# A change to a kernel

A Trainium2 kernel in raw Bass. Each change is traced through the code before it is run; then its result is given, and at the end why.

## The inputs

The reference program's inputs, by name, type and shape:

~~~text
x: float32 [16, 256, 512]
ctx_2048: float32 [16, 256, 512]
L0_xattn_ssm_kernel: float32 [32, 512]
L0_xattn_D: float32 [32]
L0_ffn_router_w: float32 [512, 8]
L0_ffn_Wa: float32 [8, 512, 128]
L0_ffn_Wb: float32 [8, 128, 512]
~~~

## The kernel

This version passes the check below. Lines that stand in the diff are not repeated here, as marked.

~~~python
from contextlib import ExitStack
import concourse.bass as bass
from concourse import mybir
F32 = mybir.dt.float32
F32R = mybir.dt.float32r
ALU = mybir.AluOpType
ACT = mybir.ActivationFunctionType
AX_X = mybir.AxisListType.X
P = 128
B = 16
HD = 8
H = 32
L = 512
NB = L // P
HALF = 2
BH = B // HALF
CH = HD * BH
REC = 36 * BH
D4 = 3 * CH
D0 = D4 + CH // 2
QREC = REC + 3 * BH
CREC = CH + 3 * BH
NREC = NB * HALF
G = 4
NG = H // G
T = G * P
E = 8
# ... lines 28 to 49 stand in the diff
        def sem(name):
            return ctx.enter_context(nc.semaphore(name))
        def bank(name):
# ... lines 53 to 121 stand in the diff
        s_e, s_eu = sem("expert_done"), sem("expert_used")
# ... lines 123 to 134 stand in the diff
                if not before(g, s, G):
                    sp.wait_ge(s_x2, head(g, s - G) + 1)
# ... lines 137 to 169 stand in the diff
                    if convs and not (last and s + 2 >= G):
# ... lines 171 to 180 stand in the diff
        @block.gpsimd
        def _(pool):
            def power(out, base, done):
                nc.gpsimd.tensor_tensor(out, base, minus_half[:, 0:1], ALU.pow).then_inc(done, 1)
            def prep(g, s):
                h = head(g, s)
                pool.wait_ge(s_c[s % 2], 16 * loads(g, s, 2))
                if not before(g, s, 1):
                    pool.wait_ge(s_cd, h)
                c = c_in[:, s % 2]
                nc.gpsimd.tensor_tensor(csum4[:], c[:, :, 0:32], c[:, :, 32:64], ALU.add).then_inc(s_cs, 1)
                pool.wait_ge(s_cs, 3 * h + 1)
                nc.gpsimd.tensor_tensor(csum2[:], csum4[:, :, 0:16], csum4[:, :, 16:32], ALU.add).then_inc(s_cs, 1)
                pool.wait_ge(s_cs, 3 * h + 2)
# ... lines 195 to 201 stand in the diff
                q = qs[:, s % 2]
                for d in (1, 2, 3):
                    nc.gpsimd.tensor_tensor(q[:, :, (d - 1) * CH:d * CH], q[:, :, D0:D0 + CH],
                                            q[:, :, D0 + d * BH:D0 + d * BH + CH], ALU.add).then_inc(s_qs, 1)
                nc.gpsimd.tensor_tensor(q[:, :, D4:D0], q[:, :, D0:D0 + 32], q[:, :, D0 + 32:D0 + 64], ALU.add)\
# ... lines 207 to 213 stand in the diff
                    pool.wait_ge(s_rt, ROUTE * (g - 1) + 1)
                power(rlen[:, i:i + 1], nn2[:, i:i + 1], s_rl)
            nc.gpsimd.memset(minus_half[:], -0.5).then_inc(s_half, 1)
            nc.gpsimd.memset(half[:], 0.5).then_inc(s_half, 1)
            nc.gpsimd.memset(comb_t[:].bitcast(F32), 0.0).then_inc(s_sel, 1)
# ... lines 219 to 225 stand in the diff
                    if (convs or s == 0) and not before(g, s, 1):
                        lengths(g, s - 1)
                    if convs and not (last and s == G - 1):
                        q_sums(g, s + 1)
            run(pool, group)
        @block.scalar
        def _(act):
            def q_out(g, s):
                h = head(g, s)
                act.wait_ge(s_qT, h + 1)
                if not before(g, s, 2):
                    act.wait_ge(s_wt, NB * (h - 1))
# ... lines 238 to 277 stand in the diff
        def _(pe):
            def transpose_blocks(out, block_of, done):
                for n in range(NB):
                    turned = pe.matmul(out[:, n * P:(n + 1) * P], block_of(n), ident, start=(n == 0),
                                       stop=(n == NB - 1), is_transpose=True, skip_group_check=True)
                turned.then_inc(done, 1)
            def turn_q(g, s):
                h = head(g, s)
                pe.wait_ge(s_qn, h + 1)
                if not before(g, s, 2):
                    pe.wait_ge(s_x2, h - 1)
                transpose_blocks(t_ps, lambda n: qn[:, n * P:(n + 1) * P], s_qT)
# ... lines 290 to 421 stand in the diff
                if r == 0:
                    dve.wait_ge(s_qs, NB * (h + 1))
                    if not before(g, s, 1):
                        dve.wait_ge(s_sum, SUMS * h)
                for f in range(HALF):
                    n = r * HALF + f
                    weighted = nc.vector.tensor_tensor(w[:, n, :], y_ps[r % 2][f][:, 0:REC], qs[:, s % 2, n, 0:REC], ALU.mult)
                weighted.then_inc(s_wt, 1)
            def sum_pairs(g, s):
                h = head(g, s)
                a = w[:, :, D0:REC]
                a2 = a.rearrange("p n (t c) -> p n t c", t=2)
                first = SUMS * h
                def add(out, in0, in1, after):
                    if after:
                        dve.wait_ge(s_sum, first + after)
# ... lines 438 to 453 stand in the diff
                h, i = head(g, s), s % G
                dve.wait_ge(s_att, h + 1)
                if not before(g, s, G):
# ... lines 457 to 482 stand in the diff
                def step(ins):
                    done[0] += 1
                    ins.then_inc(s_rt, 1)
                    dve.wait_ge(s_rt, first + done[0])
                dve.wait_ge(s_rt, first + 1)
                step(nc.vector.tensor_reduce(red[:, 0], lg[:, 0], AX_X, ALU.max))
                step(nc.vector.tensor_tensor(lg[:, 1], lg[:, 0], wide(red[:, 0]), ALU.subtract))
                step(nc.vector.scalar_tensor_tensor(lg[:, 2], lg[:, 1], 0.0, lower, ALU.is_ge, ALU.mult))
                step(nc.vector.tensor_reduce(red[:, 1], lg[:, 2], AX_X, ALU.max))
                step(nc.vector.tensor_tensor(lg[:, 3], lg[:, 2], wide(red[:, 1]), ALU.is_equal))
                step(nc.vector.scalar_tensor_tensor(lg[:, 4], lg[:, 3], -HUGE, lg[:, 1], ALU.mult, ALU.add))
                step(nc.vector.tensor_reduce(red[:, 2], lg[:, 4], AX_X, ALU.max))
                step(nc.vector.tensor_tensor(lg[:, 5], lg[:, 4], wide(red[:, 2]), ALU.is_equal))
                step(nc.vector.tensor_tensor(lg[:, 2], lg[:, 5], lower, ALU.mult))
# ... lines 497 to 554 stand in the diff
    import concourse.bacc as bacc
    from concourse.bass_utils import run_bass_kernel_spmd
    x_t = np.asarray(x).reshape(HALF, BH, H, HD, L).transpose(2, 0, 3, 1, 4).reshape(H, P, L)
    c = np.asarray(ctx_2048).reshape(HALF, BH, H, HD, NB, P)[..., ::-1].transpose(2, 5, 4, 0, 3, 1)
    c_t = np.concatenate([c, c[:, :, :, :, 0:3]], axis=4).reshape(H, P, NREC * CREC)
    consts = np.concatenate([np.eye(P, dtype=np.float32),
                             np.tile(np.arange(E, 0, -1, dtype=np.float32), (P, 1))], axis=1)
    select = np.zeros((40, E, P), np.float32)
    for e in range(E):
        select[e, e] = select[32 + e, e] = 1.0
    ins = {"x_t": x_t, "c_t": c_t, "taps": np.asarray(L0_xattn_ssm_kernel), "skip": np.asarray(L0_xattn_D).reshape(H, 1),
           "w_r": np.asarray(L0_ffn_router_w), "w_a": np.asarray(L0_ffn_Wa), "w_b": np.asarray(L0_ffn_Wb),
           "consts": consts, "select": select}
    nc = bacc.Bacc("TRN2", target_bir_lowering=False, num_devices=1)
    arrays, args = {}, []
    for name, a in ins.items():
        a = np.ascontiguousarray(a)
        arrays[f"in_{name}_dram"] = a
        args.append(nc.dram_tensor(f"in_{name}_dram", a.shape, mybir.dt.from_np(a.dtype), kind="ExternalInput").ap())
    args.append(nc.dram_tensor("out_dram", [H, P, L], F32, kind="ExternalOutput").ap())
    build(nc, *args)
    r = run_bass_kernel_spmd(nc, [arrays], core_ids=[0])
    got = np.asarray(r.results[0]["out_dram"]).reshape(H, HALF, HD, BH, L)
    return np.ascontiguousarray(got.transpose(1, 3, 0, 2, 4).reshape(B, H * HD, L))
~~~

## The check

Each version is built for the chip and then run in the instruction-level simulator with its race detector on. The run must end, and the outputs must be finite and agree with the reference within bounds. A version can fail by a data race, a semaphore race, a deadlock, NaN or inf, wrong values, a read of memory that it has not written, or a refusal by the build. The simulator fills memory that was never written with NaN and refuses most reads of bytes that still belong to an earlier tile.

## Change 1, to the kernel above

~~~diff
--- before.py
+++ after.py
@@ -28,22 +28,30 @@
 RANK = 128
 EPS = 1e-5
 HUGE = 3.0e38
-USES = E + G
 PAD = P + L
-STEPS = [[], [("T", 0)], [("T", 1)], [("T", 2)],
-         [("T", 3), ("L", 0)], [("R", 0)], [("S", 0)], [("S", 1), ("S", 2)],
-         [("S", 3)], [("S", 4)], [("S", 5)], [("S", 6), ("S", 7)],
-         [("O", 0)], [("O", 1)], [("O", 2)], [("O", 3)]]
+PARTS = [(0, 0), (0, 1), (1, 0)]
+TH = T // 2
+USES = 2 * (E + 2)
+STEPS = [[], [("T", 0), ("K", 0)], [("T", 1), ("K", 1)], [("T", 2)],
+         [("T", 3), ("L", 0)], [], [("R", 0)], [("S", 0), ("S", 1), ("S", 2)],
+         [("S", 3), ("S", 4), ("S", 5)], [("S", 6), ("S", 7), ("K", 2)], [("O", (0, 0)), ("K", 3)], [("O", (0, 1))],
+         [("O", (1, 0)), ("O", (1, 1))], [("S", 8), ("S", 9), ("S", 10)], [("S", 11), ("S", 12)],
+         [("S", 13), ("S", 14), ("S", 15)]]
+SPILL = [[("O", (2, 0))], [("O", (2, 1))], [("O", (3, 0))], [], [], [("O", (3, 1))]] + 10 * [[]]
 def head(g, s):
     return g * G + s
 def loads(g, s, ring):
     return g * (G // ring) + s // ring + 1
 def before(g, s, n):
     return isinstance(g, int) and head(g, s) < n
+def use_hidden(n):
+    return n // E * (E + 2) + n % E
+def use_output(i):
+    return i // 2 * (E + 2) + E + i % 2
 SUMS = 10
 ROUTE = 17
 def build(nc, x_t, c_t, taps, skip, w_r, w_a, w_b, consts, select, out_t):
-    padded = nc.dram_tensor("padded_taps", [H, PAD], F32, kind="Internal").ap()
+    padded = [nc.dram_tensor(f"padded_taps_{part}", [H, PAD], F32, kind="Internal").ap() for part in ("high", "low")]
     with ExitStack() as ctx:
         def sb(name, shape, dt=F32):
             return ctx.enter_context(nc.sbuf_tensor(name, shape, dt))
@@ -53,69 +61,75 @@
             return ctx.enter_context(nc.psum_tensor(name, [P, 512], F32))
         cst = sb("cst", [P, P + E])
         ident, preference = cst[:, 0:P], cst[:, P:P + E]
-        sel_f = sb("sel_f", [40, E, P])
         sel = sb("sel", [40, E, P], F32R)
         minus_half = sb("minus_half", [P, G])
-        wa = sb("wa", [P, NB, E, RANK])
+        wa = [sb(f"wa{k}", [P, NB, E, RANK], F32R) for k in range(2)]
         wb = sb("wb", [P, E, L])
-        wr = sb("wr", [P, NB, E])
-        kp = sb("kp", [H, PAD])
+        wr_f = sb("wr_f", [P, NB, E])
+        wr = [sb(f"wr{k}", [P, NB, E], F32R) for k in range(2)]
         skips = sb("skips", [H, 1])
         x_in = sb("x_in", [P, G, L])
         c_in = sb("c_in", [P, 2, NREC, CREC])
-        toep = sb("toep", [P, 2, L])
+        toep = [sb(f"toep{k}", [P, 2, L], F32R) for k in range(2)]
         csum4 = sb("csum4", [P, NREC, CH // 2])
         csum2 = sb("csum2", [P, NREC, CH // 4])
         half = sb("half", [P, NREC, BH])
         csum1 = sb("csum1", [P, NREC, BH])
         csum = sb("csum", [P, NREC, BH])
         cdiff = sb("cdiff", [P, NREC, CH])
-        pair = sb("pair", [P, 2, NREC, REC])
+        prod = sb("prod", [P, NREC, REC])
+        pair = [sb(f"pair{k}", [P, 2, NREC, REC], F32R) for k in range(2)]
+        kpp = [pair[k][0:H, 1].rearrange("p n c -> p (n c)")[:, 0:PAD] for k in range(2)]
         qn = sb("qn", [P, L])
         qs = sb("qs", [P, 2, NREC, QREC])
         w = sb("w", [P, NREC, REC])
-        u = sb("u", [P, NREC, CH])
         att = sb("att", [P, NREC, CH])
-        stat1 = sb("stat1", [P, 6])
-        mom1, mean1, dev1 = sb("mom1", [P, 2, 5]), sb("mean1", [P, 2]), sb("dev1", [P, 2])
+        kp = w[0:H].rearrange("p n c -> p (n c)")[:, 0:PAD]
+        junk = sb("junk", [P, L])
+        total1, nmean1, dev1 = sb("total1", [P, 2]), sb("nmean1", [P, 2]), sb("dev1", [P, 2])
         ve1 = sb("ve1", [P, 2])
         rstd1 = sb("rstd1", [P, 2])
         x2 = sb("x2", [P, G, L])
-        stat2 = sb("stat2", [P, 6])
-        mom2, mean2, dev2 = sb("mom2", [P, G, 5]), sb("mean2", [P, G]), sb("dev2", [P, G])
+        total2, nmean2, dev2 = sb("total2", [P, G]), sb("nmean2", [P, G]), sb("dev2", [P, G])
         ve2 = sb("ve2", [P, G])
         rstd2 = sb("rstd2", [P, G])
         nn = sb("nn", [P, G])
         nn2 = sb("nn2", [P, G])
         rlen = sb("rlen", [P, G])
         xn = sb("xn", [P, 2, L])
-        xn_t = sb("xn_t", [P, NB, T])
+        xn_t = [sb(f"xn_t{k}", [P, NB, T], F32R) for k in range(2)]
         res = sb("res", [P, G, L])
         lg = sb("lg", [P, 6, G, E])
         red = sb("red", [P, 6, G])
         ex = sb("ex", [P, G, E])
         comb = sb("comb", [P, G, E])
         comb_t = sb("comb_t", [40, T], F32R)
-        cw = sb("cw", [P, 2, T])
-        hs = sb("hs", [P, E, T])
+        cw = sb("cw", [P, 2, TH])
+        hs = sb("hs", [P, E, TH])
+        wa_f = hs[:].rearrange("p e t -> p (e t)")
+        sel_f = res[0:40].rearrange("p i l -> p (i l)")[:, 0:E * P]
         y_ps = [[bank(f"y{i}{f}") for f in range(HALF)] for i in range(2)]
         t_ps = bank("t_ps")
         m_ps = bank("m_ps")
         e_ps = [bank("e0"), bank("e1")]
         s_const, s_w, s_taps = sem("const_loaded"), sem("weights_loaded"), sem("taps_loaded")
-        s_pad0, s_padd, s_padw = sem("pad_zeroed"), sem("skip_added"), sem("padded_written")
+        s_pad0, s_padd, s_padw = sem("pad_zeroed"), sem("padded_steps"), sem("padded_written")
+        s_stage, s_wah, s_wal = sem("weights_staged"), sem("weights_high"), sem("weights_low")
+        s_wb = sem("output_weights_loaded")
         s_x = [sem(f"x_loaded{i}") for i in range(G)]
         s_c = [sem(f"c_loaded{i}") for i in range(2)]
         s_t = [sem(f"toep_loaded{i}") for i in range(2)]
         s_sel, s_selr, s_half = sem("comb_rows_zeroed"), sem("select_rounded"), sem("minus_half_ready")
-        s_bn, s_mo1, s_ve1, s_rstd1 = sem("stats1"), sem("meanvar1"), sem("var_eps1"), sem("rstd1_ready")
+        s_mo1, s_dev1, s_ve1, s_rstd1 = sem("mean_steps1"), sem("deviations1"), sem("var_eps1"), sem("rstd1_ready")
         s_cs, s_csum, s_cd, s_pair = sem("channel_sum_steps"), sem("channel_sum"), sem("channel_diff"), sem("pairs_ready")
+        s_prod, s_ph = sem("products"), sem("pairs_high")
         s_qn, s_qT, s_qev, s_qs = sem("q_normed"), sem("q_transposed"), sem("q_evacuated"), sem("q_sums")
         s_y, s_wt = sem("conv_done"), sem("weighted")
         s_sum, s_att = sem("sum_steps"), sem("att_transposed")
-        s_x2, s_bn2, s_mo2, s_ve2 = sem("x2_ready"), sem("stats2"), sem("meanvar2"), sem("var_eps2")
+        s_x2, s_mo2, s_dev2, s_ve2 = sem("x2_ready"), sem("mean_steps2"), sem("deviations2"), sem("var_eps2")
         s_rs2, s_nn0, s_nn, s_rl = sem("rstd2_ready"), sem("length_part"), sem("squared_length"), sem("rlength_ready")
-        s_res, s_xn, s_xT, s_xev = sem("residual_kept"), sem("xn_ready"), sem("xn_transposed"), sem("xn_evacuated")
+        s_res, s_xn, s_xT, s_xev = sem("residual_kept"), sem("xn_ready"), sem("xn_transposed"), sem("xn_high")
+        s_xlo = sem("xn_low")
         s_lg, s_rt, s_ex = sem("logits"), sem("routing_steps"), sem("exp_done")
         s_cT, s_cH, s_cL = sem("combine_transposed"), sem("combine_high"), sem("combine_low")
         s_cb, s_cc = sem("combine_spread"), sem("combine_copied")
@@ -123,12 +137,13 @@
         s_out = [sem(f"stored{i}") for i in range(G)]
         block = ctx.enter_context(nc.Block())
         def run(eng, group):
-            group(0, convs=True, experts=False, last=False)
-            group(1, convs=True, experts=True, last=False)
+            group(0, convs=True, experts=False, spill=False, last=False)
+            group(1, convs=True, experts=True, spill=False, last=False)
             with eng.Fori(2, NG - 1) as g:
-                group(g, convs=True, experts=True, last=False)
-            group(NG - 1, convs=True, experts=True, last=True)
-            group(NG, convs=False, experts=True, last=True)
+                group(g, convs=True, experts=True, spill=True, last=False)
+            group(NG - 1, convs=True, experts=True, spill=True, last=True)
+            group(NG, convs=False, experts=True, spill=True, last=True)
+            group(NG + 1, convs=False, experts=False, spill=True, last=True)
         @block.sync
         def _(sp):
             def load_x(g, s):
@@ -137,33 +152,40 @@
                 sp.dma_start(x_in[:, s % G, :], x_t[head(g, s)]).then_inc(s_x[s % G], 16)
             def load_c(g, s):
                 if not before(g, s, 2):
-                    sp.wait_ge(s_pair, 2 * (head(g, s) - 1))
+                    sp.wait_ge(s_prod, 2 * (head(g, s) - 1))
                 sp.dma_start(c_in[:, s % 2], c_t[head(g, s)].rearrange("p (n c) -> p n c", n=NREC))\
                     .then_inc(s_c[s % 2], 16)
             def load_toeplitz(g, s):
                 if not before(g, s, 2):
                     sp.wait_ge(s_y, NB * (head(g, s) - 1))
-                sp.dma_start(toep[:, s % 2, :], bass.AP(padded.tensor, head(g, s) * PAD + 1, [[1, P], [1, L]]))\
-                    .then_inc(s_t[s % 2], 16)
+                for k in range(2):
+                    sp.dma_start(toep[k][:, s % 2, :].bitcast(F32), bass.AP(padded[k].tensor, head(g, s) * PAD + 1, [[1, P], [1, L]]))\
+                        .then_inc(s_t[s % 2], 16)
             load_x(0, 0)
             sp.dma_start(cst[:], consts).then_inc(s_const, 16)
             load_c(0, 0)
-            sp.wait_ge(s_pad0, 1)
             sp.dma_start(kp[:, P:PAD], taps).then_inc(s_taps, 16)
             sp.dma_start(skips[:], skip).then_inc(s_taps, 16)
             load_x(0, 1)
             load_c(0, 1)
-            sp.wait_ge(s_padd, 1)
-            sp.dma_start(padded, kp[:]).then_inc(s_padw, 16)
+            sp.wait_ge(s_padd, 3)
+            for k in range(2):
+                sp.dma_start(padded[k], kpp[k].bitcast(F32)).then_inc(s_padw, 16)
             load_x(0, 2)
-            sp.wait_ge(s_padw, 16)
+            sp.dma_start(sel_f, select).then_inc(s_w, 16)
+            sp.dma_start(wr_f[:], w_r.rearrange("(c p) e -> p c e", p=P)).then_inc(s_w, 16)
+            sp.wait_ge(s_padw, 32)
             load_toeplitz(0, 0)
-            sp.dma_start(sel_f[:], select).then_inc(s_w, 16)
-            for n in range(NB):
-                sp.dma_start(wa[:, n], w_a[:, n * P:(n + 1) * P, :].rearrange("e p n -> p e n")).then_inc(s_w, 16)
-            sp.dma_start(wb[:], w_b.rearrange("e p n -> p e n")).then_inc(s_w, 16)
-            sp.dma_start(wr[:], w_r.rearrange("(c p) e -> p c e", p=P)).then_inc(s_w, 16)
-            def group(g, convs, experts, last):
+            def stage(k):
+                if k:
+                    sp.wait_ge(s_wal, k)
+                for n in range(2):
+                    sp.dma_start(wa_f[:, n * E * RANK:(n + 1) * E * RANK].rearrange("p (e n) -> p e n", e=E),
+                                 w_a[:, (2 * k + n) * P:(2 * k + n + 1) * P, :].rearrange("e p n -> p e n"))\
+                        .then_inc(s_stage, 16)
+            stage(0)
+            sp.dma_start(wb[:], w_b.rearrange("e p n -> p e n")).then_inc(s_wb, 16)
+            def group(g, convs, experts, spill, last):
                 for s in range(G):
                     if convs and not (last and s + 1 >= G):
                         load_toeplitz(g, s + 1)
@@ -171,10 +193,17 @@
                         load_c(g, s + 2)
                     if convs and not (last and s + 3 >= G):
                         load_x(g, s + 3)
+                    if before(g, 0, 1) and s == 1:
+                        stage(1)
+                    if spill and s == 2:
+                        store(g - 2, 2)
+                        store(g - 2, 3)
                 if experts:
-                    for i in range(G):
-                        sp.wait_ge(s_eu, USES * (g - 1) + E + i + 1)
-                        sp.dma_start(out_t[head(g - 1, i)], res[:, i, :]).then_inc(s_out[i], 16)
+                    store(g - 1, 0)
+                    store(g - 1, 1)
+            def store(k, i):
+                sp.wait_ge(s_eu, USES * k + use_output(i) + 1)
+                sp.dma_start(out_t[head(k, i)], res[:, i, :]).then_inc(s_out[i], 16)
             run(sp, group)
             for i in range(G):
                 sp.wait_ge(s_out[i], 16 * NG)
@@ -195,7 +224,7 @@
                 nc.gpsimd.tensor_tensor(csum1[:], csum2[:, :, 0:8], csum2[:, :, 8:16], ALU.add).then_inc(s_cs, 1)
                 pool.wait_ge(s_cs, 3 * h + 3)
                 nc.gpsimd.tensor_tensor(csum[:], csum1[:], half[:], ALU.mult).then_inc(s_csum, 1)
-                pool.wait_ge(s_ve1, 2 * h + 2)
+                pool.wait_ge(s_ve1, h + 1)
                 power(rstd1[:, s % 2:s % 2 + 1], ve1[:, s % 2:s % 2 + 1], s_rstd1)
             def q_sums(g, s):
                 pool.wait_ge(s_qev, 2 * head(g, s) + 2)
@@ -207,7 +236,7 @@
                     .then_inc(s_qs, 1)
             def lengths(g, s):
                 h, i = head(g, s), s % G
-                pool.wait_ge(s_ve2, 2 * h + 2)
+                pool.wait_ge(s_ve2, h + 1)
                 power(rstd2[:, i:i + 1], ve2[:, i:i + 1], s_rs2)
                 pool.wait_ge(s_nn, h + 1)
                 if s >= 0 and not before(g, 0, G):
@@ -219,7 +248,7 @@
             pool.wait_ge(s_half, 2)
             prep(0, 0)
             q_sums(0, 0)
-            def group(g, convs, experts, last):
+            def group(g, convs, experts, spill, last):
                 for s in range(G):
                     if convs and not (last and s == G - 1):
                         prep(g, s + 1)
@@ -238,40 +267,86 @@
                 src = t_ps[:].rearrange("p (n c) -> p n c", n=NREC)
                 nc.scalar.copy(qs[:, s % 2, :, D0:D0 + CH], src).then_inc(s_qev, 1)
                 nc.scalar.copy(qs[:, s % 2, :, REC:QREC], src[:, :, 0:3 * BH]).then_inc(s_qev, 1)
-            def keep(g, i):
-                act.wait_ge(s_x2, head(g - 1, i) + 1)
-                if not before(g, 0, 2 * G):
-                    act.wait_ge(s_out[i], 16 * (g - 1))
+            def moments(row, h, k, total, nmean, dev, steps, done):
+                nc.scalar.activation(junk[:], row, ACT.Copy, accum_out=total[:, k:k + 1]).then_inc(steps, 1)
+                act.wait_ge(steps, 2 * h + 1)
+                nc.scalar.mul(nmean[:, k:k + 1], total[:, k:k + 1], -1.0 / L).then_inc(steps, 1)
+                act.wait_ge(steps, 2 * h + 2)
+                nc.scalar.activation(junk[:], row, ACT.Square, bias=nmean[:, k:k + 1], accum_out=dev[:, k:k + 1])\
+                    .then_inc(done, 1)
+            def moments1(g, s):
+                h, k = head(g, s), s % 2
+                act.wait_ge(s_x[s % G], 16 * loads(g, s, G))
+                if not before(g, s, 2):
+                    act.wait_ge(s_qn, h - 1)
+                if not before(g, s, 3):
+                    act.wait_ge(s_dev2, h - 2)
+                elif h:
+                    act.wait_ge(s_dev1, h)
+                moments(x_in[:, s % G, :], h, k, total1, nmean1, dev1, s_mo1, s_dev1)
+            def moments2(g, s):
+                h, i = head(g, s), s % G
+                act.wait_ge(s_x2, h + 1)
+                act.wait_ge(s_dev1, min(h + 3, H) if isinstance(g, int) else h + 3)
+                moments(x2[:, i, :], h, i, total2, nmean2, dev2, s_mo2, s_dev2)
+            def split_pairs(g, s):
+                h, k = head(g, s), s % 2
+                act.wait_ge(s_prod, 2 * (h + 1))
+                if not before(g, s, 2):
+                    act.wait_ge(s_y, NB * (h - 1))
+                elif s == 1:
+                    act.wait_ge(s_padw, 32)
+                nc.scalar.copy(pair[0][:, k], prod[:]).then_inc(s_ph, 1)
+            def keep(k, i):
+                act.wait_ge(s_x2, head(k, i) + 1)
+                if not before(k, 0, G):
+                    act.wait_ge(s_out[i], 16 * k)
                 nc.scalar.copy(res[:, i, :], x2[:, i, :]).then_inc(s_res, 1)
-            def xn_out(g, i):
-                act.wait_ge(s_xT, head(g - 1, i) + 1)
-                nc.scalar.copy(xn_t[:, :, i * P:(i + 1) * P], m_ps[:].rearrange("p (c t) -> p c t", c=NB))\
+            def xn_out(k, i):
+                act.wait_ge(s_xT, head(k, i) + 1)
+                nc.scalar.copy(xn_t[0][:, :, i * P:(i + 1) * P], m_ps[:].rearrange("p (c t) -> p c t", c=NB))\
                     .then_inc(s_xev, 1)
-            def route(g):
-                act.wait_ge(s_rt, ROUTE * (g - 1) + 3)
+            def route(k):
+                act.wait_ge(s_rt, ROUTE * k + 3)
                 nc.scalar.activation(ex[:], lg[:, 1], ACT.Exp).then_inc(s_ex, 1)
-                act.wait_ge(s_cT, g)
-                if before(g, 0, 2 * G):
+                act.wait_ge(s_cT, k + 1)
+                if before(k, 0, G):
                     act.wait_ge(s_sel, 1)
                 nc.scalar.copy(comb_t[0:E, :], m_ps[0:E, :]).then_inc(s_cH, 1)
-            def spread(g, e):
-                act.wait_ge(s_cb, E * (g - 1) + e + 1)
-                if e >= 2:
-                    act.wait_ge(s_eu, USES * (g - 1) + e - 1)
-                nc.scalar.copy(cw[:, e % 2, :], m_ps[:]).then_inc(s_cc, 1)
-            def group(g, convs, experts, last):
+            def spread(k, n):
+                act.wait_ge(s_cb, 2 * E * k + n + 1)
+                if n >= 2:
+                    act.wait_ge(s_eu, USES * k + use_hidden(n - 2) + 1)
+                nc.scalar.copy(cw[:, n % 2, :], m_ps[:, 0:TH]).then_inc(s_cc, 1)
+            def group(g, convs, experts, spill, last):
                 for s in range(G):
+                    more = convs and not (last and s == G - 1)
                     for r in range(NB):
-                        if r == 2 and convs and not (last and s == G - 1):
+                        if r == 0 and more:
+                            moments1(g, s + 1)
+                        if r == 1 and (convs or (experts and s == 0)) and not before(g, s, 1):
+                            moments2(g, s - 1)
+                        if r == 2 and more:
+                            split_pairs(g, s + 1)
                             q_out(g, s + 1)
+                        if before(g, 0, 1) and r == 3 and s in (0, 1):
+                            act.wait_ge(s_stage, 32 * (s + 1))
+                            nc.scalar.copy(wa[0][:, 2 * s:2 * s + 2].rearrange("p n e r -> p (n e r)"), wa_f).then_inc(s_wah, 1)
+                        if before(g, 0, 1) and r == 3 and s == 2:
+                            act.wait_ge(s_w, 32)
+                            nc.scalar.copy(sel[:].rearrange("p e m -> p (e m)"), sel_f).then_inc(s_selr, 1)
+                            nc.scalar.copy(wr[0][:], wr_f[:]).then_inc(s_wah, 1)
                         for what, n in STEPS[s * NB + r] if experts else ():
                             if what == "T":
-                                keep(g, n)
-                                xn_out(g, n)
+                                xn_out(g - 1, n)
+                            if what == "K":
+                                keep(g - 1, n)
                             if what == "R":
-                                route(g)
+                                route(g - 1)
                             if what == "S":
-                                spread(g, n)
+                                spread(g - 1, n)
+            moments1(0, 0)
+            split_pairs(0, 0)
             q_out(0, 0)
             run(act, group)
         @block.tensor
@@ -290,132 +365,134 @@
             def convolve(g, s, r):
                 h = head(g, s)
                 if r == 0:
-                    pe.wait_ge(s_t[s % 2], 16 * loads(g, s, 2))
-                    pe.wait_ge(s_pair, 2 * (h + 1))
+                    pe.wait_ge(s_t[s % 2], 32 * loads(g, s, 2))
+                    pe.wait_ge(s_pair, h + 1)
                 if not (before(g, s, 1) and r < 2):
                     pe.wait_ge(s_wt, NB * h + r - 1)
                 for f in range(HALF):
                     for n in range(r + 1):
-                        product = pe.matmul(y_ps[r % 2][f][:, 0:REC], toep[:, s % 2, (r - n) * P:(r - n + 1) * P],
-                                            pair[:, s % 2, n * HALF + f, :], start=(n == 0), stop=(n == r))
+                        for a, b in PARTS:
+                            product = pe.matmul(y_ps[r % 2][f][:, 0:REC], toep[a][:, s % 2, (r - n) * P:(r - n + 1) * P],
+                                                pair[b][:, s % 2, n * HALF + f, :], start=(n == 0 and (a, b) == PARTS[0]),
+                                                stop=(n == r and (a, b) == PARTS[-1]))
                 product.then_inc(s_y, 1)
             def turn_attention(g, s):
                 h = head(g, s)
                 pe.wait_ge(s_sum, SUMS * (h + 1))
                 pe.wait_ge(s_qev, 2 * min(h + 2, H) if isinstance(g, int) else 2 * (h + 2))
                 transpose_blocks(t_ps, lambda n: att[:, n * HALF:(n + 1) * HALF, :], s_att)
-            def turn_x(g, i):
-                pe.wait_ge(s_xn, head(g - 1, i) + 1)
+            def turn_x(k, i):
+                pe.wait_ge(s_xn, head(k, i) + 1)
                 if i > 0:
-                    pe.wait_ge(s_xev, head(g - 1, i))
-                elif not before(g, 0, 2 * G):
-                    pe.wait_ge(s_cc, E * (g - 1))
+                    pe.wait_ge(s_xlo, head(k, i))
+                elif not before(k, 0, G):
+                    pe.wait_ge(s_cc, 2 * E * k)
                 transpose_blocks(m_ps, lambda n: xn[:, i % 2, n * P:(n + 1) * P], s_xT)
-            def logits(g):
-                pe.wait_ge(s_xev, G * g)
-                if before(g, 0, 2 * G):
-                    pe.wait_ge(s_w, 16 * (NB + 3))
+            def logits(k):
+                pe.wait_ge(s_xlo, G * (k + 1))
+                if before(k, 0, G):
+                    pe.wait_ge(s_wal, 3)
                 for i in range(G):
                     for n in range(NB):
-                        product = pe.matmul(m_ps[:, i * E:(i + 1) * E], xn_t[:, n, i * P:(i + 1) * P], wr[:, n, :],
-                                            start=(i == 0 and n == 0), stop=(n == NB - 1), skip_group_check=True)
+                        for a, b in PARTS:
+                            product = pe.matmul(m_ps[:, i * E:(i + 1) * E], xn_t[a][:, n, i * P:(i + 1) * P], wr[b][:, n, :],
+                                                start=(i == 0 and n == 0 and (a, b) == PARTS[0]),
+                                                stop=(n == NB - 1 and (a, b) == PARTS[-1]), skip_group_check=True)
                 product.then_inc(s_lg, 1)
-            def turn_combine(g):
-                pe.wait_ge(s_rt, ROUTE * g)
+            def turn_combine(k):
+                pe.wait_ge(s_rt, ROUTE * (k + 1))
                 for i in range(G):
                     turned = pe.matmul(m_ps[0:E, i * P:(i + 1) * P], comb[:, i, :], ident, start=(i == 0),
                                        stop=(i == G - 1), is_transpose=True, skip_group_check=True)
                 turned.then_inc(s_cT, 1)
-            def expert_bank(g, n):
-                if n >= 2 or not before(g, 0, 2 * G):
-                    pe.wait_ge(s_eu, USES * (g - 1) + n - 1)
-            def hidden(g, e):
-                if e == 0:
-                    pe.wait_ge(s_cL, g)
-                    if before(g, 0, 2 * G):
+            def expert_bank(k, use):
+                if use >= 2 or not before(k, 0, G):
+                    pe.wait_ge(s_eu, USES * k + use - 1)
+            def hidden(k, n):
+                half, e = n // E, n % E
+                rows = slice(half * TH, (half + 1) * TH)
+                if n == 0:
+                    pe.wait_ge(s_cL, k + 1)
+                    if before(k, 0, G):
                         pe.wait_ge(s_selr, 1)
                 else:
-                    pe.wait_ge(s_cc, E * (g - 1) + e)
-                pe.matmul(m_ps[:], sel[:, e, :], comb_t[:], start=True, stop=True).then_inc(s_cb, 1)
-                expert_bank(g, e)
-                for n in range(NB):
-                    product = pe.matmul(e_ps[e % 2][:], wa[:, n, e, :], xn_t[:, n, :], start=(n == 0), stop=(n == NB - 1))
+                    pe.wait_ge(s_cc, 2 * E * k + n)
+                pe.matmul(m_ps[:, 0:TH], sel[:, e, :], comb_t[:, rows], start=True, stop=True).then_inc(s_cb, 1)
+                expert_bank(k, use_hidden(n))
+                for c in range(NB):
+                    for a, b in PARTS:
+                        product = pe.matmul(e_ps[n % 2][:, 0:TH], wa[a][:, c, e, :], xn_t[b][:, c, rows],
+                                            start=(c == 0 and (a, b) == PARTS[0]), stop=(c == NB - 1 and (a, b) == PARTS[-1]))
                 product.then_inc(s_e, 1)
-            def outputs(g, i):
-                expert_bank(g, E + i)
-                if i == 0:
-                    pe.wait_ge(s_eu, USES * (g - 1) + E)
-                for e in range(E):
-                    product = pe.matmul(e_ps[i % 2][:], hs[:, e, i * P:(i + 1) * P], wb[:, e, :],
+            def outputs(k, i, part):
+                if part == 0:
+                    expert_bank(k, use_output(i))
+                    if i % 2 == 0:
+                        pe.wait_ge(s_eu, USES * k + use_output(i))
+                    if before(k, 0, G) and i == 0:
+                        pe.wait_ge(s_wb, 16)
+                for e in range(part * E // 2, (part + 1) * E // 2):
+                    product = pe.matmul(e_ps[i % 2][:], hs[:, e, i % 2 * P:(i % 2 + 1) * P], wb[:, e, :],
                                         start=(e == 0), stop=(e == E - 1))
-                product.then_inc(s_e, 1)
-            def group(g, convs, experts, last):
+                if part == 1:
+                    product.then_inc(s_e, 1)
+            def group(g, convs, experts, spill, last):
                 for s in range(G):
                     for r in range(NB):
                         if convs:
                             convolve(g, s, r)
-                        if r == 0 and (convs or s == 0) and not before(g, s, 1):
+                        if r == 0 and (convs or (experts and s == 0)) and not before(g, s, 1):
                             turn_attention(g, s - 1)
                         if r == 2 and convs and not (last and s == G - 1):
                             turn_q(g, s + 1)
+                        for what, n in SPILL[s * NB + r] if spill else ():
+                            outputs(g - 2, *n)
                         for what, n in STEPS[s * NB + r] if experts else ():
                             if what == "T":
-                                turn_x(g, n)
+                                turn_x(g - 1, n)
                             if what == "L":
-                                logits(g)
+                                logits(g - 1)
                             if what == "R":
-                                turn_combine(g)
+                                turn_combine(g - 1)
                             if what == "S":
-                                hidden(g, n)
+                                hidden(g - 1, n)
                             if what == "O":
-                                outputs(g, n)
+                                outputs(g - 1, *n)
             pe.wait_ge(s_const, 16)
             turn_q(0, 0)
             run(pe, group)
         @block.vector
         def _(dve):
-            def variance(row, k, h, to, s_stats, s_steps, s_done):
-                stat, mom, mean, dev, ve = to
-                m = mom[:, k]
-                nc.vector.bn_stats(stat[:], row).then_inc(s_stats, 1)
-                dve.wait_ge(s_stats, h + 1)
-                nc.vector.tensor_tensor(m[:, 0:3], stat[:, 0:3], stat[:, 3:6], ALU.add).then_inc(s_steps, 1)
-                nc.vector.tensor_tensor(m[:, 3:4], stat[:, 1:2], stat[:, 4:5], ALU.subtract).then_inc(s_steps, 1)
-                dve.wait_ge(s_steps, 3 * h + 2)
-                nc.vector.tensor_scalar(mean[:, k:k + 1], m[:, 1:2], 0.5, None, ALU.mult)
-                nc.vector.scalar_tensor_tensor(m[:, 4:5], m[:, 3:4], L / 4, m[:, 3:4], ALU.mult, ALU.mult).then_inc(s_steps, 1)
-                dve.wait_ge(s_steps, 3 * h + 3)
-                nc.vector.tensor_tensor(dev[:, k:k + 1], m[:, 4:5], m[:, 2:3], ALU.add).then_inc(s_done, 1)
-                dve.wait_ge(s_done, 2 * h + 1)
-                nc.vector.tensor_scalar(ve[:, k:k + 1], dev[:, k:k + 1], 1.0 / L, EPS, ALU.mult, ALU.add).then_inc(s_done, 1)
-            def moments(g, s):
-                h, k = head(g, s), s % 2
-                dve.wait_ge(s_x[s % G], 16 * loads(g, s, G))
-                variance(x_in[:, s % G, :], k, h, (stat1, mom1, mean1, dev1, ve1), s_bn, s_mo1, s_ve1)
+            def var_eps(h, k, dev, ve, s_dev, s_ve):
+                dve.wait_ge(s_dev, h + 1)
+                nc.vector.tensor_scalar(ve[:, k:k + 1], dev[:, k:k + 1], 1.0 / L, EPS, ALU.mult, ALU.add).then_inc(s_ve, 1)
             def norm_q(g, s):
                 h, k = head(g, s), s % 2
                 dve.wait_ge(s_rstd1, h + 1)
                 if not before(g, s, 1):
                     dve.wait_ge(s_qT, h)
-                nc.vector.tensor_scalar(qn[:], x_in[:, s % G, :], mean1[:, k:k + 1], rstd1[:, k:k + 1],
-                                        ALU.subtract, ALU.mult).then_inc(s_qn, 1)
-            def pairs(g, s):
-                h, k = head(g, s), s % 2
-                c = c_in[:, k]
+                nc.vector.tensor_scalar(qn[:], x_in[:, s % G, :], nmean1[:, k:k + 1], rstd1[:, k:k + 1],
+                                        ALU.add, ALU.mult).then_inc(s_qn, 1)
+            def products(g, s):
+                h = head(g, s)
+                c = c_in[:, s % 2]
                 dve.wait_ge(s_csum, h + 1)
                 if not before(g, s, 1):
-                    dve.wait_ge(s_pair, 2 * h)
+                    dve.wait_ge(s_pair, h)
                 nc.vector.tensor_tensor(
                     cdiff[:].rearrange("p n (k b) -> p n k b", b=BH), c[:, :, 0:CH].rearrange("p n (k b) -> p n k b", b=BH),
                     csum[:].unsqueeze(2).to_broadcast([P, NREC, HD, BH]), ALU.subtract).then_inc(s_cd, 1)
-                if not before(g, s, 2):
-                    dve.wait_ge(s_y, NB * (h - 1))
                 for d in (1, 2, 3):
-                    nc.vector.tensor_tensor(pair[:, k, :, (d - 1) * CH:d * CH], c[:, :, 0:CH],
+                    nc.vector.tensor_tensor(prod[:, :, (d - 1) * CH:d * CH], c[:, :, 0:CH],
                                             c[:, :, d * BH:d * BH + CH], ALU.mult)
-                nc.vector.tensor_tensor(pair[:, k, :, D4:D0], c[:, :, 0:32], c[:, :, 32:64], ALU.mult).then_inc(s_pair, 1)
+                nc.vector.tensor_tensor(prod[:, :, D4:D0], c[:, :, 0:32], c[:, :, 32:64], ALU.mult).then_inc(s_prod, 1)
                 dve.wait_ge(s_cd, h + 1)
-                nc.vector.scalar_tensor_tensor(pair[:, k, :, D0:REC], cdiff[:], 2.0, c[:, :, 0:CH], ALU.mult, ALU.mult).then_inc(s_pair, 1)
+                nc.vector.scalar_tensor_tensor(prod[:, :, D0:REC], cdiff[:], 2.0, c[:, :, 0:CH], ALU.mult, ALU.mult)\
+                    .then_inc(s_prod, 1)
+            def split_pairs(g, s):
+                h, k = head(g, s), s % 2
+                dve.wait_ge(s_ph, h + 1)
+                nc.vector.tensor_tensor(pair[1][:, k], prod[:], pair[0][:, k].bitcast(F32), ALU.subtract).then_inc(s_pair, 1)
             def weigh(g, s, r):
                 h = head(g, s)
                 dve.wait_ge(s_y, NB * h + r + 1)
@@ -438,16 +515,14 @@
                     nc.vector.tensor_tensor(out, in0, in1, ALU.add).then_inc(s_sum, 1)
                 dve.wait_ge(s_wt, NB * (h + 1))
                 add(a, a, w[:, :, 0:CH], 0)
-                add(u[:], w[:, :, CH:2 * CH], w[:, :, 2 * CH:D4], 0)
+                if not before(g, s, 1):
+                    dve.wait_ge(s_att, h)
+                add(att[:], w[:, :, CH:2 * CH], w[:, :, 2 * CH:D4], 0)
                 add(a2, a2, w[:, :, D4:D0].unsqueeze(2).to_broadcast([P, NREC, 2, CH // 2]), 1)
-                add(a, a, u[:], 3)
+                add(a, a, att[:], 3)
                 for d in (1, 2, 3):
                     k, lo, after = d * BH, (d - 1) * CH, 2 * d + 2
-                    out = a
-                    if d == 3:
-                        out = att[:]
-                        if not before(g, s, 1):
-                            dve.wait_ge(s_att, h)
+                    out = att[:] if d == 3 else a
                     add(out[:, :, k:CH], a[:, :, k:CH], w[:, :, lo:lo + CH - k], after)
                     add(out[:, :, 0:k], a[:, :, 0:k], w[:, :, lo + CH - k:lo + CH], after)
             def residual(g, s):
@@ -457,26 +532,33 @@
                     dve.wait_ge(s_res, h - G + 1)
                 nc.vector.tensor_tensor(x2[:, i, :], t_ps[:], x_in[:, i, :], ALU.add).then_inc(s_x2, 1)
                 dve.wait_ge(s_x2, h + 1)
-                variance(x2[:, i, :], i, h, (stat2, mom2, mean2, dev2, ve2), s_bn2, s_mo2, s_ve2)
+            def lengths(g, s):
+                h, i = head(g, s), s % G
+                var_eps(h, i, dev2, ve2, s_dev2, s_ve2)
                 dve.wait_ge(s_rs2, h + 1)
                 nc.vector.scalar_tensor_tensor(nn[:, i:i + 1], rstd2[:, i:i + 1], rstd2[:, i:i + 1], dev2[:, i:i + 1],
                                                ALU.mult, ALU.mult).then_inc(s_nn0, 1)
                 dve.wait_ge(s_nn0, h + 1)
                 nc.vector.tensor_scalar(nn2[:, i:i + 1], nn[:, i:i + 1], 1e-24, None, ALU.max).then_inc(s_nn, 1)
-            def norm_x(g, i):
-                n = head(g - 1, i)
+            def norm_x(k, i):
+                n = head(k, i)
                 dve.wait_ge(s_rs2, n + 1)
-                if i >= 2 or not before(g, 0, 2 * G):
+                if i >= 2 or not before(k, 0, G):
                     dve.wait_ge(s_xT, n - 1)
-                nc.vector.tensor_scalar(xn[:, i % 2, :], x2[:, i, :], mean2[:, i:i + 1], rstd2[:, i:i + 1],
-                                        ALU.subtract, ALU.mult).then_inc(s_xn, 1)
-            def scale_logits(g):
-                dve.wait_ge(s_lg, g)
-                dve.wait_ge(s_rl, G * g)
+                nc.vector.tensor_scalar(xn[:, i % 2, :], x2[:, i, :], nmean2[:, i:i + 1], rstd2[:, i:i + 1],
+                                        ALU.add, ALU.mult).then_inc(s_xn, 1)
+            def xn_low(k, i):
+                dve.wait_ge(s_xev, head(k, i) + 1)
+                high = xn_t[0][:, :, i * P:(i + 1) * P].bitcast(F32)
+                nc.vector.tensor_tensor(xn_t[1][:, :, i * P:(i + 1) * P], m_ps[:].rearrange("p (c t) -> p c t", c=NB),
+                                        high, ALU.subtract).then_inc(s_xlo, 1)
+            def scale_logits(k):
+                dve.wait_ge(s_lg, k + 1)
+                dve.wait_ge(s_rl, G * (k + 1))
                 nc.vector.tensor_tensor(lg[:, 0], m_ps[:, 0:G * E].rearrange("p (i e) -> p i e", i=G),
                                         rlen[:].unsqueeze(2).to_broadcast([P, G, E]), ALU.mult).then_inc(s_rt, 1)
-            def route(g):
-                first = ROUTE * (g - 1)
+            def route(k):
+                first = ROUTE * k
                 done = [1]
                 wide = lambda a: a.unsqueeze(2).to_broadcast([P, G, E])
                 lower = preference.unsqueeze(1).to_broadcast([P, G, E])
@@ -497,58 +579,76 @@
                 step(nc.vector.tensor_reduce(red[:, 3], lg[:, 2], AX_X, ALU.max))
                 step(nc.vector.tensor_tensor(lg[:, 4], lg[:, 2], wide(red[:, 3]), ALU.is_equal))
                 step(nc.vector.tensor_tensor(lg[:, 0], lg[:, 3], lg[:, 4], ALU.add))
-                dve.wait_ge(s_ex, g)
+                dve.wait_ge(s_ex, k + 1)
                 step(nc.vector.tensor_tensor(lg[:, 5], ex[:], lg[:, 0], ALU.mult))
                 step(nc.vector.reduce_sum(red[:, 4], lg[:, 5], AX_X))
                 step(nc.vector.reciprocal(red[:, 5], red[:, 4]))
                 step(nc.vector.tensor_tensor(comb[:], lg[:, 5], wide(red[:, 5]), ALU.mult))
-                dve.wait_ge(s_cH, g)
+                dve.wait_ge(s_cH, k + 1)
                 nc.vector.tensor_tensor(comb_t[32:32 + E, :], m_ps[0:E, :], comb_t[0:E, :].bitcast(F32), ALU.subtract)\
                     .then_inc(s_cL, 1)
-            def weigh_hidden(g, e):
-                dve.wait_ge(s_e, USES * (g - 1) + e + 1)
-                dve.wait_ge(s_cc, E * (g - 1) + e + 1)
-                nc.vector.tensor_tensor(hs[:, e, :], e_ps[e % 2][:], cw[:, e % 2, :], ALU.mult).then_inc(s_eu, 1)
-            def finish(g, i):
-                dve.wait_ge(s_e, USES * (g - 1) + E + i + 1)
-                dve.wait_ge(s_res, head(g - 1, i) + 1)
+            def weigh_hidden(k, n):
+                dve.wait_ge(s_e, USES * k + use_hidden(n) + 1)
+                dve.wait_ge(s_cc, 2 * E * k + n + 1)
+                nc.vector.tensor_tensor(hs[:, n % E, :], e_ps[n % 2][:, 0:TH], cw[:, n % 2, :], ALU.mult).then_inc(s_eu, 1)
+            def finish(k, i):
+                dve.wait_ge(s_e, USES * k + use_output(i) + 1)
+                dve.wait_ge(s_res, head(k, i) + 1)
                 nc.vector.tensor_tensor(res[:, i, :], e_ps[i % 2][:], res[:, i, :], ALU.add).then_inc(s_eu, 1)
-            nc.vector.memset(kp[:, 0:P], 0.0).then_inc(s_pad0, 1)
-            moments(0, 0)
+            nc.vector.memset(kp[:, 0:P], 0.0)
             dve.wait_ge(s_taps, 32)
             nc.vector.tensor_tensor(kp[:, P:P + 1], kp[:, P:P + 1], skips[:], ALU.add).then_inc(s_padd, 1)
+            dve.wait_ge(s_padd, 1)
+            nc.vector.tensor_copy(kpp[0], kp).then_inc(s_padd, 1)
+            dve.wait_ge(s_padd, 2)
+            nc.vector.tensor_tensor(kpp[1], kp, kpp[0].bitcast(F32), ALU.subtract).then_inc(s_padd, 1)
+            var_eps(0, 0, dev1, ve1, s_dev1, s_ve1)
             norm_q(0, 0)
-            pairs(0, 0)
-            def group(g, convs, experts, last):
+            products(0, 0)
+            split_pairs(0, 0)
+            def group(g, convs, experts, spill, last):
                 for s in range(G):
                     more = convs and not (last and s == G - 1)
                     for r in range(NB):
+                        if r == 3 and more:
+                            split_pairs(g, s + 1)
                         if convs:
                             weigh(g, s, r)
-                        if r == 0 and more:
-                            moments(g, s + 1)
-                        if r == 1 and (convs or s == 0) and not before(g, s, 1):
+                        if r == 1 and more:
+                            var_eps(head(g, s + 1), (s + 1) % 2, dev1, ve1, s_dev1, s_ve1)
+                        if r == 1 and (convs or (experts and s == 0)) and not before(g, s, 1):
                             residual(g, s - 1)
                         if r == 1 and more:
                             norm_q(g, s + 1)
                         if r == 2 and more:
-                            pairs(g, s + 1)
+                            products(g, s + 1)
+                        if r == 2 and (convs or (experts and s == 0)) and not before(g, s, 1):
+                            lengths(g, s - 1)
                         if r == NB - 1 and convs:
                             sum_pairs(g, s)
                         if experts and s == 0:
-                            norm_x(g, r)
-                        if before(g, 0, 1) and s == 1 and r == 0:
-                            dve.wait_ge(s_w, 16 * (NB + 3))
-                            nc.vector.tensor_copy(sel[:], sel_f[:]).then_inc(s_selr, 1)
+                            norm_x(g - 1, r)
+                        if before(g, 0, 1) and r == 3 and s in (1, 2):
+                            dve.wait_ge(s_wah, s)
+                            nc.vector.tensor_tensor(wa[1][:, 2 * s - 2:2 * s].rearrange("p n e r -> p (n e r)"), wa_f,
+                                                    wa[0][:, 2 * s - 2:2 * s].rearrange("p n e r -> p (n e r)").bitcast(F32),
+                                                    ALU.subtract).then_inc(s_wal, 1)
+                        if before(g, 0, 1) and r == 3 and s == 3:
+                            dve.wait_ge(s_wah, 3)
+                            nc.vector.tensor_tensor(wr[1][:], wr_f[:], wr[0][:].bitcast(F32), ALU.subtract).then_inc(s_wal, 1)
+                        for what, n in SPILL[s * NB + r] if spill else ():
+                            if n[1]:
+                                finish(g - 2, n[0])
                         for what, n in STEPS[s * NB + r] if experts else ():
+                            if what == "T":
+                                xn_low(g - 1, n)
                             if what == "L":
-                                scale_logits(g)
-                            if what == "R":
-                                route(g)
+                                scale_logits(g - 1)
+                                route(g - 1)
                             if what == "S":
-                                weigh_hidden(g, n)
-                            if what == "O":
-                                finish(g, n)
+                                weigh_hidden(g - 1, n)
+                            if what == "O" and n[1]:
+                                finish(g - 1, n[0])
             run(dve, group)
 def kernel(x, ctx_2048, L0_xattn_ssm_kernel, L0_xattn_D, L0_ffn_router_w, L0_ffn_Wa, L0_ffn_Wb):
     import numpy as np
~~~

### Trace

1. Hunks in diff order.
- Constants: `USES` = 20, new `PARTS` and `TH` = 256, new 16-entry `STEPS`, `SPILL`, and two use-index helpers; `padded` becomes two DRAM tensors.
- Buffers: F32R pairs `wa`, `wr`, `toep`, `pair`, `xn_t`. `kp` is a view of `w`, `kpp` of `pair` slot 1, `wa_f` of `hs`, `sel_f` of `res`. `u` and the `stat`/`mom` buffers go; `prod` and `junk` come.
- Semaphores: `s_dev1`, `s_dev2`, `s_prod`, `s_ph`, `s_xlo`, `s_stage`, `s_wah`, `s_wal`, `s_wb`.
- SP: two toeplitz loads per head, staged `wa`, split stores.
- Pool: one `s_ve1`/`s_ve2` count per head.
- ACT: `moments1`, `moments2`, `split_pairs`, weight roundings, `keep` as step "K".
- PE: three products per matmul, half-width hidden uses, outputs in two parts, spilled outputs.
- DVE: `var_eps`, `products`, low parts, `lengths` at r == 2, and `route` moved from "R" to "L".

2. SBUF bytes per partition.
- `cst` 544, `sel` 4096, `wa` 32768, `wb` 16384, `wr` and `wr_f` 384, `x_in` 8192, `c_in` 5632, `toep` 8192: 76192.
- Channel sums and `cdiff` 4352, `prod` 9216, `pair` 36864, `qn` 2048, `qs` 19968, `w` 9216, `att` 2048, `junk` 2048: 161952.
- `x2` 8192, `xn` 4096, `xn_t` 16384, `res` 8192, `lg`/`red`/`ex`/`comb` 1120, `comb_t` 2048, `cw` 2048, `hs` 8192: 212224.
- Small columns 188: 212412.

The Trainium skill's SBUF page gives about 208 KiB usable. That leaves about 400 bytes; rounding the small tensors to 32 bytes adds about 292. It fits, narrowly. PSUM stays at 8 banks.

3. Is `kp` whole before the split? The `memset` carries no increment, but the skip add follows it on DVE and `dve.wait_ge(s_padd, 1)` waits for that add, so a completed intervening DVE op separates them. The taps DMA writes columns P to PAD, disjoint from the memset. `w` is first written by `weigh(0,0,0)`, which needs `s_y`, hence the toeplitz load, `s_padw` 32 and `s_padd` 3.

4. Does `split_pairs(0,1)` overwrite `kpp` while it is being stored? `elif s == 1: act.wait_ge(s_padw, 32)` holds ACT back, and the DVE low write waits on `s_ph`.

5. Staging in group 0: SP `stage(1)` waits `s_wal` 1, from DVE at s=1, r=3. ACT at s=1, r=3 waits `s_stage` 64. DVE's work at s=1, r=3 needs `s_ph` from ACT r=2 and `s_wah` 1 from s=0, so no cycle forms. `sel_f` is read at s=2, r=3, ahead of `keep(0,0)` on the same queue, and between the two ACT waits in `moments1` at s=3 for its own later steps on `s_mo1`, which cover that read.

6. Expert counters, k=0: hidden uses 0-7, outputs 8 and 9, hidden 10-17, outputs 18 and 19. Use parity matches `n % 2` and `i % 2`. `outputs(0,0,0)` waits `s_eu` 8 and `hidden(0,8)` waits 9. `weigh_hidden(0,8)` rewrites `hs` after `s_e` reaches 11, past outputs 0 and 1 on PE, whose matmuls the skill's TensorE page says complete in program order. These counts are consistent.

7. `route` now runs on DVE at "L", while ACT's exp and PE's `turn_combine` stay at "R". "L" is in `STEPS[4]` (s=1, r=0); "R" is in `STEPS[6]` (s=1, r=2). Can ACT reach step 6 while DVE is inside `route` at step 4? Take g=1, k=0, the first group with experts.

8. DVE at g=1, step 4: `weigh(1,1,0)`, `xn_low(0,3)`, `scale_logits(0)` giving `s_rt` 1, then `route(0)`. After its max and comparison steps it reaches `dve.wait_ge(s_ex, k + 1)`, that is `s_ex` >= 1. The only increment of `s_ex` is `nc.scalar.activation(ex[:], lg[:, 1], ACT.Exp).then_inc(s_ex, 1)` in ACT's `route`, at step 6. The earlier part needs only `s_lg` and `s_rl`, due from step-4 PE work and Pool.

9. ACT at g=1, step 4: `moments1(1,2)`, head 6. It waits `s_qn` >= 5 (met) and `s_dev2` >= 4, from `moments2(1,-1)` at step 1 (met).
ACT at step 5 (s=1, r=1): the guard `r == 1 and (convs or ...)` is true, so `moments2(1,0)` runs with h = 4: `act.wait_ge(s_x2, h + 1)`, `s_x2` >= 5.

10. Who raises `s_x2` to 5? Only `residual`, on DVE. Heads 0, 1 and 2 came at s=1, 2, 3 of group 0, and head 3 as `residual(1,-1)` at g=1, step 1, so the count is 4. Head 4 is `residual(1,0)`, guarded by `r == 1` at s=1: DVE step 5, behind `route(0)` on the same instruction stream. Hence DVE step 4 waits for ACT step 6, ACT step 5 waits for DVE step 5, and neither proceeds.

11. Could another path release it? Had ACT passed, `split_pairs(1,2)` at step 6 precedes "R" and waits `s_prod` >= 14, from DVE's `products(1,2)`, also at step 6. PE is caught as well: `turn_q(1,2)` at step 6 comes before `turn_combine(0)` and waits `s_qn` >= 7, from DVE `norm_q` at step 5, while `route` ends on `s_cH`, which needs `turn_combine`. Three closed loops, all from the same move; no line breaks any of them. The old order had `route` and its ACT partner under the same step "R".

12. Does group 0 run that far? `moments2(0,0)` waits `s_dev1` >= 3, raised by `moments1(0,2)` at s=1, r=0, before it. `moments1(0,3)` waits `s_dev2` 1, raised at s=1, r=1. `STEPS` is unused there (`experts=False`), and `products(0,1)` waits `s_pair` 1 from the preamble. Group 0 drains.

13. Remaining places, briefly. `s_t` counts two loads against `32 * loads`, full counts only. `m_ps` reads of the transposed x by ACT and DVE are ordered by `s_xev`, then `s_xlo`. `att` as scratch is guarded by `dve.wait_ge(s_att, h)`. Toeplitz DMAs write through `bitcast(F32)`, so no casting DMA is issued from SP. Whether a builder check dislikes an F32 writer of an F32R operand, the Trainium skill does not say.

14. Weighing: the SBUF margin and the F32R writers are possible build refusals without positive evidence. The `route` cycle is certain on every schedule, in the first expert group. The forecast is a run that stops with DVE on `s_ex`, ACT on `s_x2` and PE on `s_qn`.

Verdict before the run: it deadlocks (chance of passing: 3 in 100).

### Result

The version deadlocked.

~~~text
DeadlockException: Deadlock detected!
simulate(): machine quiescent with 11 timeline(s) still parked — deadlock:
  Core 0: DVE waits for ACT, ACT waits for DVE.
  The program has branches, so an instruction said to be still to come may never run.
  Core 0: DVE is stuck at I-4757 (TensorTensor, kernel.py:583): exp_done (Sem154) is 0 and must be >= 1. ACT I-923 (Activation, kernel.py:311) would add 1, but comes 9 instructions after I-909, where ACT is stuck; 3 more instructions would add to it.
  Core 0: ACT is stuck at I-909 (EventSemaphore, just before kernel.py:271): x2_ready (Sem139) is 4 and must be >= 5. DVE I-4774 (TensorTensor, kernel.py:533) would add 1, but comes 10 instructions after I-4757, where DVE is stuck; 11 more instructions would add to it.
  Core 0: SP is stuck at I-113 (DMACopy, kernel.py:152): x2_ready (Sem139) is 4 and must be >= 5. DVE I-4774 (TensorTensor, kernel.py:533) would add 1, but comes 10 instructions after I-4757, where DVE is stuck; 11 more instructions would add to it.
  Core 0: PL is stuck at I-469 (TensorTen
~~~

## Trying a fix

Steps 8 to 10 hold: `exp_done` 0 is DVE's, `x2_ready` 4 is ACT's and SP's; the PL line is cut. `route` belongs under "R". Pool's unchanged guard also runs `lengths(NG + 1, -1)`, wanting `s_ve2` 36 of 32, so it needs the `experts` term the other engines have.

~~~diff
--- before.py
+++ after.py
@@ -253,5 +253,5 @@
                     if convs and not (last and s == G - 1):
                         prep(g, s + 1)
-                    if (convs or s == 0) and not before(g, s, 1):
+                    if (convs or (experts and s == 0)) and not before(g, s, 1):
                         lengths(g, s - 1)
                     if convs and not (last and s == G - 1):
@@ -645,4 +645,5 @@
                             if what == "L":
                                 scale_logits(g - 1)
+                            if what == "R":
                                 route(g - 1)
                             if what == "S":
~~~

At step 6 DVE has issued `residual`, `norm_q` and `products` before `route`, so ACT reaches its exp and PE its `turn_combine`. Pool no longer waits for a head 35 that does not exist. `m_ps` keeps the logits until `s_rt` is full, so no new overlap arises. The remaining risk is a race or a value error in the expert groups, which the failed run never reached. Chance of passing: 85 in 100.

The patched version passed the check.

The run confirms that both hunks together let the program end with outputs in bounds; the Pool hunk was not tested alone, and the patched version was not run on a chip. The patch cures the cycle, giving up one part of the change: DVE's routing steps no longer start at "L", ahead of step 5's residual. The forecast's "which the failed run never reached" is false: that run stopped inside group 1, an expert group.

## Why change 1 failed

The rule is that an in-order stream cannot pass its wait, so in a handshake between two streams, a wait ahead of the partner's half that needs the first stream's work, directly or through another engine, must be met by work that the first stream issues before its own wait. It comes from the code and the message.

In the kernel before the change, DVE had the same `s_ex` wait, but both engines' `route` stood under "R", and ACT had no `moments2`.

A chip would hang too: the counts are plain semaphore arithmetic, and the Trainium skill's TensorE page calls the ACT and DVE queues strict FIFO.

The trace in hindsight. Steps 7 to 10 decided it and hold. Step 11's PE loop through `s_cH` also recounts (`s_qn` 6 of 7). Step 2's 212412 bytes recount, with about 400 spare before rounding; that the program was built and simulated settles step 14's doubts about space and F32R writers. Step 13 passed over Pool's `(convs or s == 0)`, which would have hung in group 9; the patched version lacks that fault.

To carry over. When one engine's half of a handshake is moved to an earlier schedule step, list every wait on the partner engine between the new step and the partner's half, and those on any third engine that the partner's half needs, and check that none needs work that the moved engine issues after its own wait. When a trailing group is added, run each engine's guard with that group's flags.
